# A change to a kernel

A Trainium2 kernel in raw Bass. Each change is traced through the code before it is run; then its result is given, and at the end why.

## The inputs

From the reference program:

~~~python
kernel_name = 'mk_adaln_ffn_d1_seqx_r2_6d4edf'
~~~

The reference program's inputs, by name, type and shape:

~~~text
x: float32 [2, 2048, 512]
cond_64: float32 [2, 64]
mask_BxS_bf1: bool [2, 2048]
L0_cond_g_norm: float32 [512]
L0_cond_Wq: float32 [512, 1024]
L0_cond_Wkv: float32 [512, 128]
L0_cond_q_scale: float32 [64]
L0_cond_k_scale: float32 [64]
L0_cond_null_attn_bias: float32 [16]
L0_cond_w0: float32 [1, 512]
L0_cond_b0: float32 [512]
L0_cond_g0: float32 [512]
L0_cond_w1: float32 [512, 512]
L0_cond_b1: float32 [512]
L0_cond_g1: float32 [512]
L0_cond_w2: float32 [512, 16]
L0_cond_b2: float32 [16]
L0_cond_Wout: float32 [1024, 512]
L0_cond_g_out: float32 [512]
L0_ffn_packed_weight: int32 [65536]
L0_ffn_weight_scale: float32 [1]
L0_ffn_bias: float32 [512]
~~~

## The kernel

This version passes the check below. Parts that the changes do not touch are left out, as marked.

~~~python
from contextlib import ExitStack
import concourse.bass as bass
from concourse import mybir
from concourse.alu_op_type import AluOpType as ALU
F32 = mybir.dt.float32
F16 = mybir.dt.float16
BF16 = mybir.dt.bfloat16
I32 = mybir.dt.int32
U8 = mybir.dt.uint8
ACT = mybir.ActivationFunctionType
AX = mybir.AxisListType
P = 128
B = 2
S = 2048
D = 512
H = 16
DH = 64
KC = D // P
NT = S // P
NB = S // 512
QKW = H * DH + DH
V0 = QKW + H
PROJ = V0 + DH
REST = PROJ - H * DH
VW = DH + 1
VS = 2 * DH + 1
EPS = 1e-5
WSCALE = 64.0
UNIT = 64.0
SCORE = 8.0 / UNIT ** 2
HEADROOM = 15.0
MASKED = -30000.0
LEAD = 256
TABW = LEAD + S
TW = S
NEARER = (0, 1, 5, 9)
ROUND = 1.5 * 2.0 ** 23
HALVED = 0.5 / UNIT
LEAST = (1e-12 * WSCALE * HALVED) ** 2
HP = H // 2
BLOCKS = tuple(reversed(range(NB)))
UNITS = [(i, j) for i in BLOCKS for j in range(4 * i + 4)]
NU = len(UNITS)
RING = 10
LRING = 8
WORK = 16928
OUT_AT = 4096
LATE_AT = 12288
LAG = 6
JOIN = 15
Q_BANK = (0, 2)
REST_BANK = 4
PASSES = ((0, 0), (0, 1), (1, 0))
WHOLE_KEYS = (3,)
WHOLE = tuple(k for k, (i, j) in enumerate(UNITS) if j in WHOLE_KEYS and j < 4 * i)
POOL_LOW = tuple(k for k in range(NU) if k not in WHOLE)
SUMS = 3
SUM_TILES = (range(0, 3), range(3, 6), range(6, 8))
LATE = (0, 0, 1)
NULLS = {UNITS.index((i, 4 * i + 1)): i for i in BLOCKS}
DRAINS = {UNITS.index((i, 4 * i + 1 + q)) + LAG + LATE[q] + 1: (i, q) for i in BLOCKS for q in range(3)}
STORES = {UNITS.index((i, 4 * i + 3)) + LAG + LATE[2] + 2: i for i in BLOCKS}
def unit(k):
    i, j = UNITS[k]
    return i, j, P * max(0, j - 4 * i)
def turn(i):
    return NB - 1 - i
def sum_bank(i, q):
    return 4 + (SUMS * turn(i) + q) % 4
def since(eng, semaphore, count):
    if count > 0:
        eng.wait_ge(semaphore, count)
def steps(*phases):
    for s in range(max(at + NT + max(lag for _, lag in stages) for at, stages in phases)):
        for at, stages in phases:
            for stage, lag in stages:
                t = s - at - lag
                if 0 <= t < NT:
                    stage(t, t % 2)
def build(nc, x, cond, mask, g_norm, Wq, Wkv, q_scale, k_scale, null_bias, w0, b0, g0, w1, b1, g1,
          w2, b2, Wout, g_out, packed, w_scale, f_bias, out):
    table = nc.dram_tensor("bias_table", (H, TABW), F32, kind="Internal").ap()
    with ExitStack() as ctx:
        def sb(name, shape, dt):
            return ctx.enter_context(nc.sbuf_tensor(name, shape, dt))
        def sem(name):
            return ctx.enter_context(nc.semaphore(name))
        ps = ctx.enter_context(nc.psum_tensor("ps", [P, 8, 512], F32))
        ident = sb("ident", [P, P], F32)
        ident16 = sb("ident16", [P, P], F16)
        identb = sb("identb", [P, P], BF16)
        flip = sb("flip", [P, P], F32)
        flip16 = sb("flip16", [P, P], F16)
        pos = sb("pos", [P, NT], F32)
        ones_h = sb("ones_h", [H, P], F32)
        minus_half = sb("minus_half", [P, H + 1], F32)
        wq = sb("wq", [P, 2, KC, H * DH], F16)
        w_rest = sb("w_rest", [P, 2, KC, REST], F16)
        wout = sb("wout", [P, 2, 2 * KC, D], F16)
        gn = sb("gn", [P, KC], F32)
        gn_w = sb("gn_w", [P, KC], F32)
        ternT = sb("ternT", [P, KC, D], BF16)
        gout_b = sb("gout_b", [P, D], F32)
        fbias_b = sb("fbias_b", [P, D], F32)
        dequant = sb("dequant", [P, 1], F32)
        qs_b = sb("qs_b", [P, DH], F32)
        qk_scale = sb("qk_scale", [P, DH], F32)
        null_v = sb("null_v", [P, VW], F32)
        null_shift = sb("null_shift", [P, H], F32)
        mask8 = sb("mask8", [P, B * NT], U8)
        maskf = sb("maskf", [P, B * NT], F32)
        mask_r = sb("mask_r", [P, B * NT], F32)
        qo = sb("qo", [P, H, S // 2], F32)
        qT = qo[:, :, :].bitcast(F16)
        o_all = qo[:, :, :].rearrange("p h (t d) -> p h t d", d=DH)
        kT = sb("kT", [P, 2, S], F16)
        vals = sb("vals", [P, NT, VS], F16)
        vals_w = sb("vals_w", [P, len(WHOLE_KEYS), VW], F32)
        p_null = sb("p_null", [P, NT, H], F32)
        tab = sb("tab", [P, 2, TW], F32)
        work = sb("work", [P, WORK], F32)
        cursor = [0]
        def carve(region, *shape):
            n = 1
            for s in shape:
                n *= s
            a = region[:, cursor[0]:cursor[0] + n]
            cursor[0] += n
            if len(shape) == 2:
                return a.rearrange("p (a b) -> p a b", a=shape[0])
            if len(shape) == 3:
                return a.rearrange("p (a b c) -> p a b c", a=shape[0], b=shape[1])
            return a
        flat_tab = tab[:, :, :].rearrange("p e c -> p (e c)")
        cursor[0] = 0
        x_re = carve(flat_tab, 2, D)
        x_in = carve(flat_tab, 2, D)
        xn = x_in
        xhl = carve(flat_tab, 2, D).bitcast(F16).rearrange("p u (a n) -> p u a n", a=2)
        xT = carve(flat_tab, 2, KC * P).bitcast(F16).rearrange("p u (a c r) -> p u a c r", a=2, r=P)
        cursor[0] = 0
        rest = carve(work, 2, REST)
        sq = carve(work, QKW)
        kn = carve(work, 2, DH)
        khl = carve(work, 2, 2 * DH).bitcast(F16).rearrange("p a (f w) -> p a f w", w=DH)
        assert cursor[0] <= OUT_AT
        cursor[0] = LATE_AT
        qn = carve(work, 2, H * DH)
        qhl = carve(work, 2, H * DH).bitcast(F16).rearrange("p a (h w) -> p a h w", w=P)
        assert cursor[0] <= WORK
        def q_part(u, low):
            first = qhl[:, u, 0, 0:1]
            return bass.AP(first.tensor, first.offset + (DH if low else 0),
                           [first.ap[0], [2 * P, HP], [DH if low else 3 * DH, 2], [1, DH]])
        cursor[0] = 0
        probs = carve(work, RING, 1024).rearrange("p r (e c) -> p r e c", e=2)
        low = carve(work, LRING, 512).bitcast(F16).rearrange("p r (e c) -> p r e c", e=2)
        high = probs.bitcast(BF16).rearrange("p r e (c two) -> p r e c two", two=2)[:, :, :, :, 1]
        assert NU % RING == 0 and NU % LRING == 0
        null_tmp = carve(work, 2, 8 * VW).rearrange("p u (t d) -> p u t d", t=8)
        o_part = carve(work, 8, VW)
        o_sum = carve(work, 2, 8 * DH).rearrange("p u (t d) -> p u t d", t=8)
        assert cursor[0] <= WORK
        stats = sb("stats", [P, 2, 6], F32)
        mv = sb("mv", [P, 2, 2], F32)
        ve = sb("ve", [P, 2, 1], F32)
        rstd = sb("rstd", [P, 2, 1], F32)
        ss = sb("ss", [P, 2, H + 1], F32)
        root = sb("root", [P, 2, H + 1], F32)
        least = sb("least", [P, H + 1], F32)
        near = sb("near", [P, H + 1], F32)
        quot = sb("quot", [P, H + 1], F32)
        twice = sb("twice", [P, H + 1], F32)
        rinv = sb("rinv", [P, 2, H + 1], F32)
        rec = sb("rec", [P, 2, 8], F32)
        cursor[0] = OUT_AT
        o_hl = carve(work, 2, H * DH).bitcast(F16).rearrange("p u (a n) -> p u a n", a=2)
        oT = carve(work, 2, H * DH).bitcast(F16).rearrange("p u (a c r) -> p u a c r", a=2, r=P)
        y = carve(work, 2, D)
        xb = carve(work, 2, D)
        yq = carve(work, 2, D // 2).bitcast(BF16)
        yT = carve(work, 2, D // 2).bitcast(BF16).rearrange("p u (c r) -> p u c r", c=KC)
        o_fin = carve(work, 2, D)
        assert cursor[0] <= LATE_AT
        amax = sb("amax", [P, 1], F32)
        amx = sb("amx", [P, 2, 1], F32)
        arec = sb("arec", [P, 1], F32)
        ascale = sb("ascale", [P, 1], F32)
        rowscale = sb("rowscale", [P, NT], F32)
        flat = qo[:, :, :].rearrange("p h s -> p (h s)")
        cursor[0] = 0
        w1_sb = carve(flat, KC, D)
        w2_sb = carve(flat, KC, H)
        w0_b, b0_b, g0_b, b1_b, g1_b = (carve(flat, D) for _ in range(5))
        hid_e = carve(flat, 2, 2, D + 1)
        hid = hid_e[:, :, :, 0:D]
        hid_q = carve(flat, 2, D // 2 + 1).bitcast(BF16)
        hid_g = carve(flat, 2, 2, D)
        hid_s = carve(flat, 2, 2, D)
        hidT = carve(flat, 2, 2, D).rearrange("p l u (c r) -> p l u c r", c=KC)
        nk_b, nk_w, nk_n = (carve(flat, DH) for _ in range(3))
        assert cursor[0] <= H * S // 2
        cursor[0] = 0
        wq_in = carve(work, KC * H * DH)
        wout_in = [carve(work, KC * D) for _ in range(2)]
        null_prod = carve(work, H * DH)
# ... lines 207 to 241 left out
        M = [{n: sem(f"m{l}_{n}") for n in ("h", "q", "rstd", "g", "s", "T", "Tc", "mm")}
# ... lines 243 to 265 left out
        CB = 2 * NU
        passed = sem("passed")
        def alone(eng):
            eng.sem_inc(passed, 1)
        SPLIT_Q = {5 + 3 * c: c for c in range(KC)}
        SPLIT_O = {6 + 3 * c: c for c in range(KC)}
        block = ctx.enter_context(nc.Block())
        @block.sync
        def _(sp):
            sp.sem_inc(tab_ld, 16)
            def bc(a):
                return a.partition_broadcast(P)
# ... lines 278 to 301 left out
            def batch(b):
                def load_x(t, u):
                    since(sp, b_xTl, NT * b + t - 1)
                    alone(sp)
                    sp.dma_start(x_in[:, u, :], x[b, t * P:(t + 1) * P, :]).then_inc(x_ld[u], 16)
                    if b == 0 and t == 7:
                        sp.wait_ge(bias_done, 1)
                        alone(sp)
                        sp.dma_start(table, bias_t).then_inc(table_stored, 16)
                def turn_x(t, u):
                    g = NT * b + t
                    sp.wait_ge(b_xTl, g + 1)
                    for n in range(3):
                        since(sp, b_proj[n], g - 1)
                    sp.dma_start_transpose(xT[:, u, :, :, :].rearrange("p a c r -> p (a c) r"),
                                           xhl[:, u, :, :].rearrange("p a n -> p (a n)")).then_inc(b_xd[u], 16)
                def turn_q(t, u):
                    g = NT * b + t
                    if t == 0 and b:
                        sp.wait_ge(c_low, NT * b)
                    elif t == 0:
                        sp.wait_ge(M[1]["mm"], NT)
                    sp.wait_ge(b_lo, g + 1)
                    sp.dma_start_transpose(qT[:, :, t * P:(t + 1) * P],
                                           qhl[:, u, :, :].rearrange("p h w -> p (h w)")).then_inc(b_qd[u], 16)
                def attend():
                    sp.wait_ge(table_stored, 16)
                    for n in range(3):
                        sp.wait_ge(b_proj[n], NT * (b + 1))
                    with sp.Fori(0, HP) as hp:
                        for i in BLOCKS:
                            k = UNITS.index((i, 4 * i + 3))
                            sp.wait_ge(biased, (b * HP + hp - 1) * NU + k + 1 + CB)
                            sp.wait_ge(tab_ld, 16 * ((b * HP + hp) * NB + turn(i)) + 16)
                            alone(sp)
                            src = bass.AP(table.tensor, hp * (2 * TABW) + 1 + P + 512 * i, [[1, P], [TABW, 2], [1, 512]])
                            sp.dma_start(tab[:, :, 512 * i:512 * i + 512], src).then_inc(tab_ld, 16)
                    sp.wait_ge(expd, (b + 1) * HP * NU)
                    alone(sp)
                def reload_x(t, u):
                    sp.wait_ge(c_xb, NT * b + t + 1)
                    alone(sp)
                    sp.dma_start(x_re[:, u, :], x[b, (NT - 1 - t) * P:(NT - t) * P, :]).then_inc(c_xr[u], 16)
                def turn_o(t, u):
                    g = NT * b + t
                    if t == 0:
                        sp.wait_ge(pv_done, (b + 1) * HP * NU + RING)
                    sp.wait_ge(c_low, g + 1)
                    sp.wait_ge(c_z, g + 1)
                    sp.dma_start_transpose(oT[:, u, :, :, :].rearrange("p a c r -> p (a c) r"),
                                           o_hl[:, u, :, :].rearrange("p a n -> p (a n)")).then_inc(c_Td[u], 16)
                def turn_y(t, u):
                    g = NT * b + t
                    sp.wait_ge(c_yq, g + 1 + 1)
                    sp.wait_ge(c_f, g + 1)
                    sp.dma_start_transpose(yT[:, u, :, :], yq[:, u, :]).then_inc(c_yTd[u], 16)
# ... lines 358 to 366 left out
        def _(pool):
# ... lines 368 to 390 left out
            def m_gain(layer):
                def f(t, u):
                    s = M[layer]
                    if layer == 0:
                        since(pool, ld_in, 16 * 3)
                    else:
                        since(pool, ld_mid, 16 * 2)
                    pool.wait_ge(s["h"], t + 1)
                    since(pool, s["s"], t - 1)
                    pool.tensor_tensor(hid_g[:, layer, u, :], hid[:, layer, u, :], (g0_b, g1_b)[layer],
                                       ALU.mult).then_inc(s["g"], 1)
                return f
            def m_power(layer):
                def f(t, u):
                    s = M[layer]
                    pool.wait_ge(s["q"], t + 1)
                    since(pool, s["s"], t - 1)
                    pool.tensor_tensor(m_rstd[:, layer, u, :], m_var[:, layer, u, :], minus_half[:, 0:1], ALU.pow
                                       ).then_inc(s["rstd"], 1)
                return f
# ... lines 411 to 440 left out
            def batch(b):
                def b_power(t, u):
                    pool.wait_ge(b_ve, NT * b + t + 1)
                    pool.tensor_tensor(rstd[:, u, :], ve[:, u, :], minus_half[:, 0:1],
                                       ALU.pow).then_inc(b_rstd, 1)
                def b_klow(t, u):
                    pool.wait_ge(b_khi, NT * b + t + 1)
                    pool.tensor_tensor(khl[:, u, 2:4, :], kn[:, u, :].unsqueeze(1).to_broadcast([P, 2, DH]),
                                       khl[:, u, 0:2, :], ALU.subtract).then_inc(b_klo, 1)
                def b_low(t, u):
                    pool.wait_ge(b_hi, NT * b + t + 1)
                    pool.tensor_tensor(q_part(u, 1), qn[:, u, :].rearrange("p (g e d) -> p g e d", e=2, d=DH),
                                       q_part(u, 0), ALU.subtract).then_inc(b_lo, 1)
                def b_xlow(t, u):
                    pool.wait_ge(b_xTh, NT * b + t + 1)
                    pool.tensor_tensor(xhl[:, u, 1, :], xn[:, u, :], xhl[:, u, 0, :], ALU.subtract).then_inc(b_xTl, 1)
                project = [(b_xlow, 1), (b_low, 5), (b_power, 0), (b_klow, 4)]
                def low_part(hp, k):
                    n = (b * HP + hp) * NU + k
                    i, j, c0 = unit(k)
                    r = k % RING
                    pool.wait_ge(expd, n + 1)
                    pool.wait_ge(pv_done, n + 1 + RING - LRING)
                    pool.tensor_tensor(low[:, k % LRING, :, c0:512], probs[:, r, :, c0:512], high[:, r, :, c0:512],
                                       ALU.subtract).then_inc(low_pool, 1)
                def attend():
                    pool.wait_ge(b_pn, b + 1)
                    alone(pool)
                    with pool.Fori(0, HP) as hp:
                        for k in POOL_LOW:
                            low_part(hp, k)
                def o_lows(t, u):
                    tile = NT - 1 - t
                    pool.wait_ge(c_high, NT * b + t + 1)
                    pool.tensor_tensor(o_hl[:, u, 1, :].rearrange("p (h d) -> p h d", d=DH),
                                       o_all[:, :, tile, :],
                                       o_hl[:, u, 0, :].rearrange("p (h d) -> p h d", d=DH), ALU.subtract
                                       ).then_inc(c_low, 1)
                def c_power(t, u):
                    pool.wait_ge(c_ve, NT * b + t + 1)
                    pool.wait_ge(c_as, NT * b + t + 1)
                    pool.tensor_tensor(rstd[:, u, :], ve[:, u, :], minus_half[:, 0:1],
                                       ALU.pow).then_inc(c_rstd, 1)
                def c_resid(t, u):
                    if t == 0:
                        pool.wait_ge(pv_done, (b + 1) * HP * NU + RING)
                    pool.wait_ge(c_xr[u], 8 * (NT * b + t - u) + 16)
                    pool.wait_ge(c_fin, NT * b + t + 1)
                    pool.tensor_tensor(xb[:, u, :], x_re[:, u, :], fbias_b[:, :], ALU.add).then_inc(c_xb, 1)
# ... lines 490 to 498 left out
        def _(act):
# ... lines 500 to 504 left out
            def m_square(layer):
                def f(t, u):
                    s = M[layer]
                    act.wait_ge(s["h"], t + 1)
                    since(act, s["rstd"], t - 1)
                    since(act, s["q"], t)
                    act.activation(hid_q[:, layer, 0:D + 1], hid_e[:, layer, u, :], ACT.Square, scale=D ** -0.5,
                                   accum_out=m_var[:, layer, u, :]).then_inc(s["q"], 1)
                return f
            def m_silu(layer):
                def f(t, u):
                    s = M[layer]
                    act.wait_ge(s["g"], t + 1)
                    act.wait_ge(s["rstd"], t + 1)
                    since(act, s["T"], t - 1)
                    act.activation(hid_s[:, layer, u, :], hid_g[:, layer, u, :], ACT.Silu,
                                   scale=m_rstd[:, layer, u, :]).then_inc(s["s"], 1)
                return f
            def m_copy(layer):
                def f(t, u):
                    s = M[layer]
                    act.wait_ge(s["T"], t + 1)
                    since(act, s["mm"], t - 1)
                    act.copy(hidT[:, layer, u, :, :], ps[:, layer, :].rearrange("p (c r) -> p c r", c=KC)
                             ).then_inc(s["Tc"], 1)
                return f
# ... lines 531 to 550 left out
            def batch(b):
                def b_xhigh(t, u):
                    g = NT * b + t
                    act.wait_ge(b_xn, g + 1 + 2)
                    since(act, b_xd[u], 16 * (g // 2))
                    act.copy(xhl[:, u, 0, :], xn[:, u, :]).then_inc(b_xTh, 1)
                def b_rest(t, u):
                    g = NT * b + t
                    act.wait_ge(b_kn, g + 1)
                    act.wait_ge(b_vT, g + 1)
                    act.wait_ge(b_snd, g + 1)
                    act.wait_ge(b_proj[2], g + 1)
                    act.copy(rest[:, u, :], ps[:, REST_BANK, 0:REST]).then_inc(b_qc, 1)
                def b_ksquare(t, u):
                    g = NT * b + t
                    act.wait_ge(b_qc, g + 1)
                    act.wait_ge(b_ss, g + 1)
                    act.activation(sq[:, H * DH:QKW], rest[:, u, 0:DH], ACT.Square, scale=HALVED).then_inc(b_sq, 1)
                def b_square(t, u):
                    g = NT * b + t
                    for n in range(2):
                        act.wait_ge(b_proj[n], g + 1)
                    act.wait_ge(b_ss, g + 1)
                    act.activation(sq[:, 0:H * DH].rearrange("p (a c) -> p a c", a=2), ps[:, Q_BANK[u]:Q_BANK[u] + 2, :],
                                   ACT.Square, scale=HALVED).then_inc(b_sq, 1)
                def b_rootof(t, u):
                    g = NT * b + t
                    act.wait_ge(b_ss, g + 1 + 1)
                    act.wait_ge(b_rinv, g + 1)
                    act.activation(root[:, u, :], ss[:, u, :], ACT.Sqrt).then_inc(b_root, 1)
                def b_high(t, u):
                    g = NT * b + t
                    act.wait_ge(b_qn, g + 1 + 2)
                    since(act, b_qd[u], 16 * (g // 2))
                    act.copy(q_part(u, 0), qn[:, u, :].rearrange("p (g e d) -> p g e d", e=2, d=DH)
                             ).then_inc(b_hi, 1)
                def b_khigh(t, u):
                    g = NT * b + t
                    act.wait_ge(b_kn, g + 1 + 2)
                    act.wait_ge(b_turned, g + 1)
                    act.copy(khl[:, u, 0:2, :], kn[:, u, :].unsqueeze(1).to_broadcast([P, 2, DH])).then_inc(b_khi, 1)
                def b_keys(t, u):
                    act.wait_ge(b_turned, NT * b + t + 1 + 2)
                    act.copy(kT[:, :, t * P:(t + 1) * P], ps[:, 7, 0:2 * P].rearrange("p (a r) -> p a r", r=P)
                             ).then_inc(b_cd, 1)
                def b_vhigh(t, u):
# ... lines 597 to 599 left out
                    act.wait_ge(b_vT, g + 1 + 2)
                    if t in WHOLE_KEYS:
                        at = vals_w[:, WHOLE_KEYS.index(t), :]
                        act.activation(at[:, 0:DH], ps[:, 7, 2 * P:2 * P + DH], ACT.Copy, scale=mask_r[:, g:g + 1]
                                       ).then_inc(b_vw, 1)
# ... lines 605 to 609 left out
                def exps(hp, k):
                    n = (b * HP + hp) * NU + k
                    i, j, c0 = unit(k)
                    act.wait_ge(biased, n + 1 + CB)
                    act.activation(probs[:, k % RING, :, c0:512], probs[:, k % RING, :, c0:512], ACT.Exp
                                   ).then_inc(expd, 1)
                def null_part(hp, i):
                    m = (b * HP + hp) * NB + turn(i)
                    act.wait_ge(o_added, 3 * m + 3)
                    for t in range(8):
                        last = act.activation(null_tmp[:, i % 2, t, :], null_v[:, :], ACT.Copy,
                                              scale=p_null[:, 4 * i + t // 2, bass.ds(2 * hp + t % 2, 1)])
                    last.then_inc(null_ready, 1)
                def store_o(hp, i):
                    m = (b * HP + hp) * NB + turn(i)
                    act.wait_ge(o_rec, m + 2)
                    act.wait_ge(o_added, 3 * m + 3 + 6)
                    for t in range(8):
                        last = act.activation(o_all[:, bass.ds(2 * hp + t % 2, 1), 4 * i + t // 2, :].squeeze(1),
                                              o_sum[:, i % 2, t, :], ACT.Copy, scale=rec[:, i % 2, t:t + 1])
                    last.then_inc(o_stored, 1)
                def heads(hp, first):
                    for k in range(NU):
                        exps(hp, k)
                        if k in NULLS:
                            null_part(hp, NULLS[k])
                        if k in STORES:
                            store_o(hp, STORES[k])
                        if not first and k + NU in STORES:
                            store_o(hp - 1, STORES[k + NU])
                def attend():
                    act.wait_ge(b_sall, b + 1)
                    act.activation(p_null[:, :, :], p_null[:, :, :], ACT.Exp).then_inc(b_pn, 1)
                    heads(0, True)
                    with act.Fori(1, HP) as hp:
                        heads(hp, False)
                    store_o(HP - 1, BLOCKS[-2])
                    act.wait_ge(o_stored, (b + 1) * HP * NB + 2 - 1)
                    act.wait_ge(pv_done, (b + 1) * HP * NU + RING - (RING - 4))
                def store_last(t, u):
                    if t:
                        return
                    store_o(HP - 1, BLOCKS[-1])
                    act.wait_ge(o_stored, (b + 1) * HP * NB + 2)
                def o_highs(t, u):
                    since(act, c_Td[u], 16 * ((NT * b + t) // 2))
                    act.copy(o_hl[:, u, 0, :].rearrange("p (h d) -> p h d", d=DH),
                             o_all[:, :, NT - 1 - t, :]).then_inc(c_high, 1)
                def store(t, u):
                    act.wait_ge(c_fin, NT * b + t + 1 + 2)
                    act.dma_start(out[b, (NT - 1 - t) * P:(NT - t) * P, :], o_fin[:, u, :]).then_inc(c_out[u], 16)
# ... lines 661 to 671 left out
        def _(dve):
# ... lines 673 to 676 left out
            def centred(vector, k):
                dve.tensor_reduce(v_mean[:, k:k + 1], vector, AX.X, ALU.add).then_inc(centre, 1)
                dve.wait_ge(centre, 3 * k + 1)
                dve.tensor_scalar(v_mean[:, k:k + 1], v_mean[:, k:k + 1], -1.0 / D, None, ALU.mult).then_inc(centre, 1)
                dve.wait_ge(centre, 3 * k + 2)
                dve.tensor_scalar(vector, vector, v_mean[:, k:k + 1], None, ALU.add).then_inc(centre, 1)
# ... lines 683 to 687 left out
            def w1_means():
                dve.wait_ge(ld_w1, 16)
                dve.tensor_reduce(w_mean[:, :], w1_sb, AX.X, ALU.add).then_inc(w_sums, 1)
                dve.wait_ge(w_sums, 1)
                dve.tensor_scalar(w_mean[:, :], w_mean[:, :], -1.0 / D, None, ALU.mult).then_inc(w_sums, 1)
            def ternary_weights():
                dve.wait_ge(ld_tern, 16)
                for s in range(KC):
                    dve.tensor_scalar(tern_i[:, s, :], packed_sb, 2 * s, 3, ALU.logical_shift_right,
                                      ALU.bitwise_and).then_inc(tern_chain, 1)
                dve.wait_ge(tern_chain, KC)
                dve.tensor_scalar(tern, tern_i, 1.0, None, ALU.subtract).then_inc(tern_ready, 1)
            def small_setup():
                dve.wait_ge(ld_small, 16 * 7)
                dve.tensor_tensor(qk_scale[:, :], qk_scale[:, :], qs_b[:, :], ALU.mult).then_inc(setup_chain, 1)
                dve.tensor_tensor(nk_w, nk_b, nk_b, ALU.mult).then_inc(setup_chain, 1)
                dve.wait_ge(setup_chain, 2)
                dve.tensor_reduce(qk_abs[:, :], qk_scale[:, :], AX.X, ALU.max, apply_absolute_value=True
                                  ).then_inc(setup_chain, 1)
                dve.tensor_reduce(nk_ss[:, :], nk_w, AX.X, ALU.add).then_inc(setup_chain, 1)
                dve.wait_ge(setup_chain, 4)
                dve.tensor_scalar(nk_sm[:, :], nk_ss[:, :], 1e-24, UNIT ** -2, ALU.max, ALU.mult
                                  ).then_inc(null_done, 1)
            def null_key():
                dve.wait_ge(null_rs, 1)
                dve.scalar_tensor_tensor(out=nk_n, in0=nk_b, scalar=nk_r[:, 0:1],
                                         in1=qk_scale[:, :], op0=ALU.mult, op1=ALU.mult).then_inc(setup_chain, 1)
                dve.tensor_scalar(dequant[:, :], ws_b[:, :], 1.0 / 127.0, None, ALU.mult).then_inc(setup_chain, 1)
                dve.wait_ge(ld_gain, 16)
                dve.tensor_scalar(gn_w[:, :], gn[:, :], WSCALE, None, ALU.mult).then_inc(w_gain, 1)
                dve.wait_ge(tern_turned, 1)
                for k in range(2):
                    dve.tensor_copy(ternT[:, 2 * k:2 * k + 2, :],
                                    ps[:, 4 + k, :].bitcast(BF16).rearrange("p (c n) -> p c n", c=2)
                                    ).then_inc(tern_copied, 1)
            def second_vector():
                dve.wait_ge(ld_mid, 16 * 2)
                centred(b1_b, 2)
                dve.wait_ge(centre, 9)
# ... lines 727 to 743 left out
            def null_sum(t, u):
                if t in SPLIT_Q:
                    c = SPLIT_Q[t]
                    dve.wait_ge(wn_prod, c + 1)
                    dve.tensor_reduce(w_null[:, c * H:(c + 1) * H], null_prod.rearrange("p (h d) -> p h d", d=DH),
                                      AX.X, ALU.add).then_inc(wn_sum, 1)
            def m_hidden(layer):
                def f(t, u):
                    s = M[layer]
                    since(dve, s["g"], t - 1)
                    since(dve, s["q"], t - 1)
                    if layer == 0:
                        dve.scalar_tensor_tensor(out=hid[:, 0, u, :], in0=w0_b, scalar=pos[:, t:t + 1], in1=b0_b,
                                                 op0=ALU.mult, op1=ALU.add).then_inc(s["h"], 1)
                    else:
                        dve.wait_ge(M[0]["mm"], t + 1)
                        dve.tensor_tensor(hid[:, 1, u, :], ps[:, 2 + u, :], b1_b, ALU.add).then_inc(s["h"], 1)
                return f
            def m_bias(t, u):
                dve.wait_ge(M[1]["mm"], t + 1)
                dve.tensor_scalar(bias_t[:, t * P + LEAD:(t + 1) * P + LEAD], ps[0:H, 4 + t % 2, 0:P], b2_c[:, 0:1],
                                  None, ALU.add).then_inc(bias_row, 1)
            def m_setup(t, u):
                if t < 4:
                    (w1_means, second_vector, lambda: (ternary_weights(), small_setup()), null_key)[t]()
            def m_most(t, u):
                dve.wait_ge(bias_row, t + 1)
                dve.tensor_reduce(bmaxs[:, t:t + 1], bias_t[:, t * P + LEAD:(t + 1) * P + LEAD], AX.X, ALU.max
                                  ).then_inc(bias_most, 1)
            def mask_turned(t, u):
                if t == 5:
                    dve.wait_ge(ld_mask, 16)
                    dve.tensor_scalar(maskf[:, :], mask8[:, :], 1.0 / WSCALE, None, ALU.mult).then_inc(mask_ready, 1)
                if t == 7:
                    dve.wait_ge(mask_mm, 1)
                    dve.tensor_copy(mask_r[:, :], ps[:, 6, 64:64 + B * NT]).then_inc(mask_ready, 1)
                    dve.wait_ge(mask_ready, 2)
            def bias_shift(t, u):
                if t != NT - 1:
                    return
                dve.wait_ge(bias_most, NT)
                dve.tensor_reduce(bmax[:, :], bmaxs[:, :], AX.X, ALU.max).then_inc(bias_chain, 1)
                dve.wait_ge(bias_chain, 1)
                dve.tensor_tensor(bmax2[:, :], bmax[:, :], nb_c[:, :], ALU.max).then_inc(bias_chain, 1)
                dve.wait_ge(bias_chain, 2)
                dve.scalar_tensor_tensor(out=bmax[:, :], in0=qk_abs[0:H, :], scalar=8.0, in1=bmax2[:, :],
# ... lines 790 to 796 left out
            def null_shifted(t, u):
                if t != NT - 1:
                    return
                dve.wait_ge(shift_mm, 1)
                dve.tensor_tensor(null_shift[:, :], ps[:, 6, 0:H], nb_b[:, :], ALU.add).then_inc(null_shift_ok, 1)
            network = [(m_bias, 4), (m_hidden(0), 0), (m_setup, 0), (m_hidden(1), 2), (w_low, 0), (null_sum, 0),
                       (mask_turned, 0), (m_most, 4), (bias_shift, 5), (null_shifted, 7)]
            def batch(b):
                def ones(t, u):
                    if t == 0:
                        dve.tensor_scalar(vals[:, :, DH:VW].rearrange("p t o -> p (t o)"),
                                          mask_r[:, b * NT:(b + 1) * NT], WSCALE, None, ALU.mult).then_inc(ones_set, 1)
                def b_stat(t, u):
                    g = NT * b + t
                    dve.wait_ge(x_ld[u], 8 * (g - u) + 16)
                    dve.bn_stats(stats[:, u, :], x_in[:, u, :]).then_inc(b_st, 1)
                    dve.wait_ge(b_st, g + 1)
                    alone(dve)
                    dve.bn_aggr(mv[:, u, :], stats[:, u, :]).then_inc(b_mv, 1)
                    dve.wait_ge(b_mv, g + 1)
                    dve.tensor_scalar(ve[:, u, :], mv[:, u, 1:2], EPS, None, ALU.add).then_inc(b_ve, 1)
                def b_norm(t, u):
                    g = NT * b + t
                    dve.wait_ge(b_rstd, g + 1)
                    dve.tensor_scalar(xn[:, u, :], x_in[:, u, :], mv[:, u, 0:1], rstd[:, u, :],
                                      ALU.subtract, ALU.mult).then_inc(b_xn, 1)
                def b_sum(t, u):
                    g = NT * b + t
                    dve.wait_ge(b_sq, 2 * g + 2)
                    dve.wait_ge(b_rinv, g + 1)
                    dve.tensor_reduce(ss[:, u, :], sq.rearrange("p (h d) -> p h d", d=DH), AX.X, ALU.add
                                      ).then_inc(b_sr, 1)
                def b_least(t, u):
                    dve.wait_ge(b_sr, NT * b + t + 1)
                    dve.tensor_tensor(ss[:, u, :], ss[:, u, :], least[:, :], ALU.max).then_inc(b_ss, 1)
                def b_lengths(t, u):
                    g = NT * b + t
# ... lines 834 to 845 left out
                def b_unit(t, u):
                    g = NT * b + t
                    dve.wait_ge(b_rinv, g + 1 + 2)
                    since(dve, b_lo, g - 1)
                    dve.tensor_tensor(qn[:, u, :].rearrange("p (h d) -> p h d", d=DH),
                                      ps[:, Q_BANK[u]:Q_BANK[u] + 2, :].rearrange("p a (h d) -> p (a h) d", d=DH),
                                      rinv[:, u, 0:H].unsqueeze(2).to_broadcast([P, H, DH]), ALU.mult
                                      ).then_inc(b_qn, 1)
                def b_key(t, u):
                    g = NT * b + t
                    dve.wait_ge(b_rinv, g + 1 + 2)
                    dve.wait_ge(b_qc, g + 1)
                    since(dve, b_klo, g - 1)
                    dve.scalar_tensor_tensor(out=kn[:, u, :], in0=rest[:, u, 0:DH], scalar=rinv[:, u, H:H + 1],
                                             in1=qk_scale[:, :], op0=ALU.mult, op1=ALU.mult).then_inc(b_kn, 1)
                def b_null(t, u):
                    dve.wait_ge(b_rinv, NT * b + t + 1 + 2)
                    dve.tensor_tensor(p_null[:, t, :], rest[:, u, DH:DH + H], rinv[:, u, 0:H], ALU.mult).then_inc(b_snd, 1)
                def b_values(t, u):
                    g = NT * b + t
                    v = ps[:, 7, 2 * P:2 * P + DH]
                    dve.wait_ge(b_vh, g + 1 + 1)
                    dve.scalar_tensor_tensor(out=vals[:, t, VW:VS], in0=v,
                                             scalar=mask_r[:, g:g + 1],
                                             in1=vals[:, t, 0:DH], op0=ALU.mult,
                                             op1=ALU.subtract).then_inc(b_vl, 1)
                project = [(ones, 3), (b_norm, 1), (b_null, 5), (b_lengths, 4), (b_values, 4), (b_unit, 4), (b_stat, 0),
                           (b_sum, 3), (b_key, 4), (b_least, 3)]
                def bias(hp, k):
                    n = (b * HP + hp) * NU + k
                    i, j, c0 = unit(k)
                    if i == BLOCKS[0] and j in NEARER:
                        dve.wait_ge(tab_ld, 16 * ((b * HP + hp) * NB + NEARER.index(j) + 1) + 16)
                    dve.wait_ge(scored, n + 1)
                    dve.wait_ge(pv_done, n + 1)
# ... lines 881 to 885 left out
                def drain(hp, i, q):
                    m = (b * HP + hp) * NB + turn(i)
                    if q == 2:
                        dve.wait_ge(pv_done, (b * HP + hp) * NU + UNITS.index((i, 4 * i + 3)) + 1 + RING)
                    else:
                        dve.wait_ge(summed, 2 * m + q + 1)
# ... lines 892 to 905 left out
                def heads(hp, first):
                    for k in range(NU):
                        if k in DRAINS:
                            drain(hp, *DRAINS[k])
                        if not first and k + NU in DRAINS:
                            drain(hp - 1, *DRAINS[k + NU])
                        bias(hp, k)
                def attend():
                    dve.wait_ge(null_shift_ok, 1)
                    dve.wait_ge(b_snd, NT * (b + 1) + 2)
                    dve.scalar_tensor_tensor(out=p_null[:, :, :], in0=p_null[:, :, :], scalar=SCORE,
                                             in1=null_shift[:, :].unsqueeze(1).to_broadcast([P, NT, H]),
                                             op0=ALU.mult, op1=ALU.add).then_inc(b_sall, 1)
                    for u in range(2):
                        dve.wait_ge(c_out[u], 16 * (NT // 2) * b + 16)
                    heads(0, True)
                    with dve.Fori(1, HP) as hp:
                        heads(hp, False)
                    for k in sorted(DRAINS):
                        if k >= NU:
                            drain(HP - 1, *DRAINS[k])
                def c_stat(t, u):
                    g = NT * b + t
                    dve.wait_ge(c_z, g + 1 + 2)
                    dve.bn_stats(stats[:, u, :], ps[:, 2 + u, :]).then_inc(c_st, 1)
                    dve.wait_ge(c_st, g + 1)
                    alone(dve)
                    dve.bn_aggr(mv[:, u, :], stats[:, u, :]).then_inc(c_mv, 1)
                    dve.wait_ge(c_mv, g + 1)
                    dve.tensor_scalar(ve[:, u, :], mv[:, u, 1:2], EPS * WSCALE ** 2, None, ALU.add
                                      ).then_inc(c_ve, 1)
                def c_norm(t, u):
                    g = NT * b + t
                    dve.wait_ge(c_mv, g + 1)
                    since(dve, c_yq, g)
                    dve.scalar_tensor_tensor(out=y[:, u, :], in0=ps[:, 2 + u, :], scalar=mv[:, u, 0:1], in1=gout_b[:, :],
                                             op0=ALU.subtract, op1=ALU.mult).then_inc(c_zn, 1)
                def c_quant(t, u):
                    g = NT * b + t
                    dve.wait_ge(c_zn, g + 1 + 2)
                    dve.tensor_reduce(amax[:, :], y[:, u, :], AX.X, ALU.max, apply_absolute_value=True
                                      ).then_inc(c_am, 1)
                    dve.wait_ge(c_am, g + 1)
                    dve.wait_ge(c_rstd, g + 1)
                    dve.tensor_scalar(amx[:, u, :], amax[:, :], rstd[:, u, :], 1e-5, ALU.mult, ALU.max).then_inc(c_amx, 1)
                    dve.wait_ge(c_amx, g + 1)
                    dve.reciprocal(arec[:, :], amx[:, u, :]).then_inc(c_rec, 1)
# ... lines 953 to 959 left out
                    dve.wait_ge(c_y1, g + 1 + 2)
                    dve.tensor_scalar(y[:, u, :], y[:, u, :], -128.0, ROUND, ALU.max, ALU.add).then_inc(c_y2, 1)
                    dve.wait_ge(c_y2, g + 1)
                    since(dve, c_yTd[u], 16 * (g // 2))
                    dve.tensor_scalar(yq[:, u, :], y[:, u, :], ROUND, None, ALU.subtract).then_inc(c_yq, 1)
                def c_final(t, u):
                    g = NT * b + t
                    dve.wait_ge(c_f, g + 1 + 2)
                    dve.wait_ge(c_xb, g + 1 + 2)
                    dve.wait_ge(c_rs, g + 1)
                    dve.wait_ge(c_out[u], 8 * (g - u) + 16)
                    dve.scalar_tensor_tensor(out=o_fin[:, u, :], in0=ps[:, 5 + u, :],
                                             scalar=rowscale[:, t:t + 1], in1=xb[:, u, :],
                                             op0=ALU.mult, op1=ALU.add).then_inc(c_fin, 1)
# ... lines 974 to 982 left out
        def _(pe):
# ... lines 984 to 986 left out
            def m_turn(layer):
                def f(t, u):
                    s = M[layer]
                    pe.wait_ge(s["s"], t + 1)
                    since(pe, s["Tc"], t)
                    for c in range(KC):
                        last = pe.transpose(ps[:, layer, c * P:(c + 1) * P],
                                            hid_s[:, layer, u, c * P:(c + 1) * P], ident[:, :])
                    last.then_inc(s["T"], 1)
                return f
            def m_first(t, u):
                if t == 0:
                    pe.wait_ge(w_centred, KC)
                pe.wait_ge(M[0]["Tc"], t + 1)
                since(pe, M[1]["h"], t - 1)
                for c in range(KC):
                    last = pe.matmul(ps[:, 2 + u, :], hidT[:, 0, u, c, :], w1_sb[:, c, :], start=c == 0,
                                     stop=c == KC - 1)
                last.then_inc(M[0]["mm"], 1)
            def m_ternary(t, u):
                if t == 2:
                    pe.wait_ge(tern_ready, 1)
                    for c in range(KC):
                        for s in range(KC):
                            at = (c % 2) * D + s * P
                            last = pe.transpose(ps[:, 4 + c // 2, :].bitcast(BF16)[:, at:at + P],
                                                tern[:, s, c * P:(c + 1) * P], identb[:, :])
                    last.then_inc(tern_turned, 1)
            def m_second(t, u):
                if t == 0:
                    pe.wait_ge(tern_copied, 2)
                    pe.wait_ge(ld_w2, 16)
                pe.wait_ge(M[1]["Tc"], t + 1)
                since(pe, bias_row, t - 1)
                for c in range(KC):
                    last = pe.matmul(ps[0:H, 4 + u, 0:P], w2_sb[:, c, :], hidT[:, 1, u, c, :], start=c == 0,
                                     stop=c == KC - 1)
                last.then_inc(M[1]["mm"], 1)
            def mask_turned(t, u):
                if t == 6:
                    pe.wait_ge(mask_ready, 1)
                    pe.matmul(ps[:, 6, 64:64 + B * NT], flip[:, :], maskf[:, :], start=True, stop=True).then_inc(mask_mm, 1)
            def shift_spread(t, u):
                if t == NT - 1:
                    pe.wait_ge(bias_chain, 5)
                    pe.matmul(ps[:, 6, 0:H], ones_h[:, :], diag[:, :], start=True, stop=True).then_inc(shift_mm, 1)
            network = [(m_first, 2), (m_turn(1), 3), (m_turn(0), 1), (m_ternary, 0), (m_second, 3), (mask_turned, 0),
                       (shift_spread, 6)]
            def batch(b):
                def b_project(*columns):
                    def f(t, u):
                        g = NT * b + t
                        if g == 0:
                            pe.wait_ge(wq_low, KC)
                            pe.wait_ge(wo_low, 2 * KC)
                            pe.wait_ge(rest_done, 1)
                        pe.wait_ge(b_xd[u], 16 * (g // 2 + 1))
                        for n in columns:
                            w = (512, 512, REST)[n]
                            if n == 2:
                                since(pe, b_qc, g)
                            else:
                                pe.wait_ge(b_qn, g + 1)
                            if g == 0:
                                pe.wait_ge(*((M[0]["Tc"], NT), (M[1]["Tc"], NT), (bias_row, NT - 1))[n])
                            elif g == 1 and n < 2:
                                pe.wait_ge(M[1]["h"], NT)
                            elif t == 1 and n < 2:
                                pe.wait_ge(c_zn, NT * b + 2)
                            bank = REST_BANK if n == 2 else Q_BANK[u] + n
                            for k, (rows, cols) in enumerate(PASSES):
                                for c in range(KC):
                                    right = wq[:, cols, c, 512 * n:512 * n + w] if n < 2 else w_rest[:, cols, c, :]
                                    last = pe.matmul(ps[:, bank, 0:w], xT[:, u, rows, c, :], right,
                                                     start=k == c == 0, stop=k == len(PASSES) - 1 and c == KC - 1)
                            last.then_inc(b_proj[n], 1)
                    return f
                def b_turn_k(t, u):
                    g = NT * b + t
                    pe.wait_ge(b_klo, g + 1)
                    pe.wait_ge(b_cd, g + 1)
                    pe.wait_ge(b_vl, g + 1 + min(t + 2, NT) - t)
                    for a in range(2):
                        last = pe.matmul(ps[:, 7, a * P:(a + 1) * P],
                                         khl[:, u, 2 * a:2 * a + 2, :].rearrange("p a d -> p (a d)"),
                                         flip16[:, :], start=True, stop=True)
                    last.then_inc(b_turned, 1)
                def b_turn_v(t, u):
                    g = NT * b + t
                    pe.wait_ge(b_qc, g + 1)
                    pe.wait_ge(b_vl, g + 1)
                    since(pe, b_cd, g)
                    pe.matmul(ps[:, 7, 2 * P:2 * P + DH], flip[:, :], rest[:, u, DH + H:REST], start=True, stop=True).then_inc(b_vT, 1)
                project = [(b_project(2), 3), (b_project(1), 3), (b_turn_v, 4), (b_project(0), 3), (b_turn_k, 5)]
                def full(hp, k, start):
                    i, j, c0 = unit(k)
                    for e in range(2):
                        last = pe.matmul(ps[:, 2 * (k % 2) + e, c0:512], kT[:, 0, j * P:(j + 1) * P],
                                         qT[:, 2 * hp + e, 512 * i + c0:512 * i + 512], start=start, stop=not start)
                    return last
                def halves(hp, k, start):
                    i, j, c0 = unit(k)
                    for e in range(2):
                        last = pe.matmul(ps[:, 2 * (k % 2) + e, c0:512], kT[e * DH:(e + 1) * DH, 1, j * P:(j + 1) * P],
                                         qT[e * DH:(e + 1) * DH, 2 * hp + e, 512 * i + c0:512 * i + 512],
                                         start=start, stop=not start, tile_position=(e * DH, 0))
                    return last
                def score_two(hp, k):
                    n = (b * HP + hp) * NU + k
                    pe.wait_ge(biased, n - 1 + CB)
                    full(hp, k, True)
                    halves(hp, k, False).then_inc(scored, 1)
                    pe.wait_ge(biased, n + CB)
                    halves(hp, k + 1, True)
                    full(hp, k + 1, False).then_inc(scored, 1)
                def weigh(hp, k, q):
                    n = (b * HP + hp) * NU + k
                    i, j, c0 = unit(k)
                    m = (b * HP + hp) * NB + turn(i)
                    tiles = [t for t in SUM_TILES[q] if t // 2 >= j - 4 * i]
                    if not tiles:
                        return
                    rings = (k % RING, k % LRING)
                    if j == 0:
                        pe.wait_ge(o_added, 3 * m + q + 3)
                    pe.wait_ge(expd, n + 1)
                    if k in WHOLE:
                        for t in tiles:
                            last = pe.matmul(
                                ps[:, sum_bank(i, q), (t % SUMS) * VS:(t % SUMS) * VS + VW],
                                probs[:, rings[0], t % 2, (t // 2) * P:(t // 2 + 1) * P],
                                vals_w[:, WHOLE_KEYS.index(j), :], start=False, stop=False, skip_group_check=True)
                        if q == 2:
                            last.then_inc(pv_done, 1)
                        return
                    for part, parts in enumerate((high, low)):
                        if part:
                            pe.wait_ge(low_pool, (b * HP + hp) * len(POOL_LOW) + POOL_LOW.index(k) + 1)
                        for t in tiles:
                            s, e = t // 2, t % 2
                            w = (VS, VW)[part]
                            last = pe.matmul(
                                ps[:, sum_bank(i, q), (t % SUMS) * VS:(t % SUMS) * VS + w],
                                parts[:, rings[part], e, s * P:(s + 1) * P], vals[:, j, 0:w],
                                start=(part == 0 and j == 0 and t % SUMS == 0),
                                stop=(part == 1 and j == 4 * i + s), skip_group_check=True)
                    if q == 2:
                        last.then_inc(pv_done, 1)
                    elif j == 4 * i + 1 + q:
                        last.then_inc(summed, 1)
                def weigh_slot(hp, s):
                    for late, qs in ((1, (2,)), (0, (0, 1))):
                        k = s - LAG - late
                        for q in qs:
                            if 0 <= k < NU:
                                weigh(hp, k, q)
                            elif k < 0 and hp:
                                weigh(hp - 1, k + NU, q)
                def attend():
                    pe.wait_ge(b_cd, NT * (b + 1) + 1)
                    pe.wait_ge(b_vl, NT * (b + 1) + 1)
                    pe.wait_ge(ones_set, b + 1)
                    pe.wait_ge(b_vw, 2 * len(WHOLE_KEYS) * (b + 1))
                    pe.wait_ge(b_pn, b + 1)
                    for u in range(2):
                        pe.wait_ge(b_qd[u], 16 * (NT // 2) * (b + 1))
                    for hp in range(HP):
                        for k in range(0, NU, 2):
                            score_two(hp, k)
                            weigh_slot(hp, k)
                            weigh_slot(hp, k + 1)
                    for k in range(NU, NU + LAG + 1):
                        weigh_slot(HP - 1, k)
                def c_project(t, u):
                    g = NT * b + t
                    pe.wait_ge(c_Td[u], 16 * (g // 2 + 1))
                    pe.wait_ge(c_zn, g + 1)
                    for k, (rows, cols) in enumerate(PASSES):
                        for c in range(2 * KC):
                            last = pe.matmul(ps[:, 2 + u, :], oT[:, u, rows, c, :], wout[:, cols, c, :],
                                             start=k == c == 0, stop=k == len(PASSES) - 1 and c == 2 * KC - 1)
                    last.then_inc(c_z, 1)
                def c_ternary(t, u):
                    g = NT * b + t
                    pe.wait_ge(c_yTd[u], 16 * (g // 2 + 1))
                    pe.wait_ge(c_fin, g + 1)
                    for c in range(KC):
                        last = pe.matmul(ps[:, 5 + u, :], yT[:, u, c, :], ternT[:, c, :], start=c == 0,
                                         stop=c == KC - 1)
                    last.then_inc(c_f, 1)
                return project, attend, [(c_ternary, 5), (c_project, 2)]
            project0, attend0, output0 = batch(0)
            project1, attend1, output1 = batch(1)
            steps((0, network), (JOIN, project0))
            attend0()
            steps((0, output0), (JOIN, project1))
            attend1()
            steps((0, output1))
_INS = ["x", "cond_64", "mask_BxS_bf1", "L0_cond_g_norm", "L0_cond_Wq", "L0_cond_Wkv", "L0_cond_q_scale",
        "L0_cond_k_scale", "L0_cond_null_attn_bias", "L0_cond_w0", "L0_cond_b0", "L0_cond_g0",
        "L0_cond_w1", "L0_cond_b1", "L0_cond_g1", "L0_cond_w2", "L0_cond_b2", "L0_cond_Wout",
        "L0_cond_g_out", "L0_ffn_packed_weight", "L0_ffn_weight_scale", "L0_ffn_bias"]
def kernel(**inputs):
    import numpy as np
    import concourse.bacc as bacc
    from concourse.bass_utils import run_bass_kernel_spmd
    nc = bacc.Bacc("TRN2", target_bir_lowering=False, num_devices=1)
    arrays, args = {}, []
    for name in _INS:
        a = np.ascontiguousarray(inputs[name])
        if a.dtype == np.bool_:
            a = a.view(np.uint8)
        arrays[f"in_{name}"] = a
        args.append(nc.dram_tensor(f"in_{name}", a.shape, mybir.dt.from_np(a.dtype), kind="ExternalInput").ap())
    args.append(nc.dram_tensor("out_x", (B, S, D), F32, kind="ExternalOutput").ap())
    build(nc, *args)
    r = run_bass_kernel_spmd(nc, [arrays], core_ids=[0])
    return r.results[0]["out_x"]
~~~

## The check

Each version is built for the chip and then run in the instruction-level simulator with its race detector on. The run must end, and the outputs must be finite and agree with the reference within bounds. A version can fail by a data race, a semaphore race, a deadlock, NaN or inf, wrong values, a read of memory that it has not written, or a refusal by the build. The simulator fills memory that was never written with NaN and refuses most reads of bytes that still belong to an earlier tile.

## Change 1, to the kernel above

~~~diff
--- before.py
+++ after.py
@@ -1,3 +1,4 @@
+import itertools
 from contextlib import ExitStack
 import concourse.bass as bass
 from concourse import mybir
@@ -51,14 +52,16 @@
 Q_BANK = (0, 2)
 REST_BANK = 4
 PASSES = ((0, 0), (0, 1), (1, 0))
-WHOLE_KEYS = (3,)
+WHOLE_KEYS = (2, 8)
 WHOLE = tuple(k for k, (i, j) in enumerate(UNITS) if j in WHOLE_KEYS and j < 4 * i)
 POOL_LOW = tuple(k for k in range(NU) if k not in WHOLE)
 SUMS = 3
 SUM_TILES = (range(0, 3), range(3, 6), range(6, 8))
-LATE = (0, 0, 1)
+LATE = (0, 1, 2)
 NULLS = {UNITS.index((i, 4 * i + 1)): i for i in BLOCKS}
-DRAINS = {UNITS.index((i, 4 * i + 1 + q)) + LAG + LATE[q] + 1: (i, q) for i in BLOCKS for q in range(3)}
+DRAINS = {}
+for i, q in itertools.product(BLOCKS, range(3)):
+    DRAINS[max([UNITS.index((i, 4 * i + 1 + q)) + LAG + LATE[q] + 1] + [slot + 1 for slot in DRAINS])] = (i, q)
 STORES = {UNITS.index((i, 4 * i + 3)) + LAG + LATE[2] + 2: i for i in BLOCKS}
 def unit(k):
     i, j = UNITS[k]
@@ -1135,13 +1138,12 @@
                     elif j == 4 * i + 1 + q:
                         last.then_inc(summed, 1)
                 def weigh_slot(hp, s):
-                    for late, qs in ((1, (2,)), (0, (0, 1))):
-                        k = s - LAG - late
-                        for q in qs:
-                            if 0 <= k < NU:
-                                weigh(hp, k, q)
-                            elif k < 0 and hp:
-                                weigh(hp - 1, k + NU, q)
+                    for q in reversed(range(3)):
+                        k = s - LAG - LATE[q]
+                        if 0 <= k < NU:
+                            weigh(hp, k, q)
+                        elif k < 0 and hp:
+                            weigh(hp - 1, k + NU, q)
                 def attend():
                     pe.wait_ge(b_cd, NT * (b + 1) + 1)
                     pe.wait_ge(b_vl, NT * (b + 1) + 1)
@@ -1155,7 +1157,7 @@
                             score_two(hp, k)
                             weigh_slot(hp, k)
                             weigh_slot(hp, k + 1)
-                    for k in range(NU, NU + LAG + 1):
+                    for k in range(NU, NU + LAG + LATE[2]):
                         weigh_slot(HP - 1, k)
                 def c_project(t, u):
                     g = NT * b + t
~~~

### Trace

1. The diff, in order.
 - `itertools` is imported.
 - `WHOLE_KEYS` goes from `(3,)` to `(2, 8)`. That resizes `vals_w` and alters `WHOLE`, `POOL_LOW`, the `low_pool` counts and the `b_vw` total.
 - `LATE` becomes `(0, 1, 2)`, which moves `DRAINS`, `STORES` and the PE slots.
 - `DRAINS` is built by a loop that pushes colliding slots later.
 - `weigh_slot` runs q = 2, 1, 0, each with its own lag. It touches banks 4..7, `summed`, `pv_done` and `o_added`.
 - The PE tail becomes `range(NU, NU + LAG + LATE[2])`.

2. Constants. Blocks 3, 2, 1, 0 hold units 0-15, 16-27, 28-35 and 36-39, so NU = 40. Whole units need `j < 4 * i`: block 3 gives 2 and 8, block 2 gives 18 (j = 8 is not below 8), block 1 gives 30 and block 0 none. Every one has c0 = 0 and j different from 0, so the `start` matmul and the `o_added` wait at j == 0 stay in the ordinary path. The `summed` increment and `stop` sit at j >= 4i and are not skipped.

3. Is `vals_w` filled for both keys? `b_vhigh` tests `t in WHOLE_KEYS` and writes `vals_w[:, WHOLE_KEYS.index(t), :]`. PE reads the same index for j and waits for `b_vw` at `2 * len(WHOLE_KEYS) * (b + 1)`, now 4 and 8. One increment per key is printed. The second, which would cover column DH, is in left-out lines, so it is not judged. The printed activation takes its input from bank 7 ahead of later ACT work, and neither t = 2 nor t = 8 changes that.

4. Can batch 1 overwrite `vals_w` too early? ACT leaves `attend` only after `pv_done >= (b+1)*HP*NU + 4`. With the initial RING = 10 that means units 0..33 of the last head pair are complete. The last whole reads are unit 30 for key 2 and unit 8 for key 8. Both are covered.

5. `low` indexing. PE waits for `POOL_LOW.index(k) + 1` on the same list that Pool walks with `for k in POOL_LOW`. With 36 entries per head pair the counts agree. A whole unit leaves its `low` slot unused. Slot reuse needs unit n-8 done through `pv_done >= n + 3`.

6. Space. `vals_w` grows by 65 * 4 = 260 bytes. The printed tensors are: `work` 67712, `qo` 65536, `wq` 16384, `wout` 16384, `tab` 16384, `kT` 8192, `vals` 4128, `ternT` 4096, `gout_b` plus `fbias_b` 4096, `w_rest` 2304, `p_null` 1024, `vals_w` 520, and about 4500 in small ones. That comes to roughly 211300 of about 212800. More small tensors sit in left-out lines, so the total cannot be formed. The growth is small, but some doubt stays.

7. `DRAINS` by hand. Block 3: 13+7 = 20, 14+8 = 22, 15+9 = 24. Block 2: 32, 34, 36. Block 1: 40, 42, 44. Block 0: the raw value 44 collides and is lifted to 45, then 46 and 48. That is twelve distinct, increasing keys. In the next head pair, keys 40..48 act at k = 0, 2, 4, 5, 6, 8, before that head's own 20. After the last pair the tail walks `sorted(DRAINS)`. The order is g = 3m + q throughout.

8. Does each drain find its sum finished without a cycle? PE finishes q0 of unit 13 in slot 19, q1 of 14 in slot 21 and q2 of 15 in slot 23. DVE drains before `bias` 20, 22 and 24. Slots 18 and 19 follow the scoring of 18 and 19, which needs biases only through 17. The middle block gives 31, 33, 35 against 32, 34, 36. Block 1 gives 39, 41, 43 against 40, 42, 44. Block 0 gives 43, 45, 47 against 45, 46, 48. An even key D needs slot D-1, which lies in PE's group D-2, ahead of any need for bias D. `summed` rises q0 then q1 per block, with block 1's q1 in slot 41 before block 0's q0 in 43. This matches `2 * m + q + 1`.

9. Bank reuse. The bank is 4 + g % 4, and `o_added >= 3m + q + 3` with an initial 6 (read from `store_o`'s `3 * m + 3 + 6`) means drain g-4 is done.
 - Head start: q0 in slot 6 needs (1,2) at DVE 4; q1 in slot 7 needs (0,0) at 5; q2 in slot 8 needs (0,1) at 6.
 - Block 2: slots 22, 23, 24 need DVE 8, 20, 22.
 - Block 1: slots 34, 35, 36 need 24, 32, 34.
 - Block 0: slots 42, 43, 44 need 36, 40, 42.

 Each drain comes earlier and depends only on earlier PE slots. Two engines never share a bank here.

10. Is RING = 10 still deep enough with q2 two slots late? `bias` n needs unit n-10, finished in slot n-2, whose group precedes scoring of n's pair. Pool's `low_part` for u needs u-8, done in slot u, while `weigh` of u starts in slot u+6. No cycle forms.

 Does `pv_done` still release a whole slot? For a unit k, q0 runs in slot k+6, q1 in k+7 and q2 in k+8. The Trainium skill's tensor page says MATMULs start and complete in program order, so the q2 increment covers the earlier reads.

11. ACT side. `STORES` is 25, 37, 45 and 49. Drain q2 comes at DVE 24, 36, 44 and 48, so each store follows `exps` one unit later. `null_part` at 13, 25, 33 and 37 needs the block two turns back drained: DVE 4, 8, 24 and 36. At 25 and 37 the null part precedes the store, and both waits are already reachable. Slots 45 and 49 become 5 and 9 of the next pair. The last two are issued by `store_o(HP - 1, ...)` and `store_last`. How `drain` guards `rec` and `o_sum` is in left-out lines.

12. Tail. `range(40, 48)` ends with slot 47, where q2 has k = 39. That is the final `pv_done`, so `pv_done` reaches HP*NU + 10 and `turn_o` can go. `o_hl` covers floats 4096..6143, which are `probs` slots 4 and 5, used last by units 34 and 35. The ACT wait covers only through 33. What closes the gap is `store_o(HP - 1, BLOCKS[-2])`, which waits for drain (1,2), and that drain waits for `pv_done` of unit 35.

13. Values. A whole unit multiplies fp32 `probs` by fp32 `vals_w` into the VW columns. This replaces the split products and loses no part. `start` at t % 3 == 0 still opens each bank before its other tiles.

14. Weighing. No fault was met on the printed lines. The riskiest access is q2's late start in a reused sum bank, such as slot 24 on the bank of drain (3,1). It is closed by `pe.wait_ge(o_added, 3 * m + q + 3)` with the drain at 22. The residual doubt lies in the space total and the hidden parts of `drain` and `b_vhigh`. The forecast is that the version passes.

Verdict before the run: it passes the check (chance of passing: 84 in 100).

### Result

The version passed the check. It also gave the right result on a Trainium2 chip.

## Why change 1 passed

A near version deadlocked:

~~~text
DeadlockException: Deadlock detected!
simulate(): machine quiescent with 30 timeline(s) still parked — deadlock:
  core 0 I-11052: parked on SemWait { wait: SyncWait { sync_type: semaphore, id: 197, ant_name: Some("biased"), wait_mode: sem_ge_imm, wait_value: Some(125), wait_reg: None }, receive_overhead_ns: 29 }
  core 0 I-1280: parked on SemWait { wait: SyncWait { sync_type: semaphore, id: 198, ant_name: Some("expd"), wait_mode: sem_ge_reg, wait_value: None, wait_reg: Some("Pool_tmp_1276") }, receive_overhead_ns: 8 }
[cut]
~~~

From that version to this one:

~~~diff
--- before.py
+++ after.py
@@ -1,2 +1,3 @@
+import itertools
 from contextlib import ExitStack
 import concourse.bass as bass
@@ -59,5 +60,7 @@
 LATE = (0, 1, 2)
 NULLS = {UNITS.index((i, 4 * i + 1)): i for i in BLOCKS}
-DRAINS = {UNITS.index((i, 4 * i + 1 + q)) + LAG + LATE[q] + 1: (i, q) for i in BLOCKS for q in range(3)}
+DRAINS = {}
+for i, q in itertools.product(BLOCKS, range(3)):
+    DRAINS[max([UNITS.index((i, 4 * i + 1 + q)) + LAG + LATE[q] + 1] + [slot + 1 for slot in DRAINS])] = (i, q)
 STORES = {UNITS.index((i, 4 * i + 3)) + LAG + LATE[2] + 2: i for i in BLOCKS}
 def unit(k):
~~~

With `LATE = (0, 1, 2)`, two drains claim slot 44. `(1, 2)` gives 35 + 6 + 2 + 1 and `(0, 0)` gives 37 + 6 + 0 + 1. A dict keeps one value per key, a rule of the code's Python. The new loop's `[slot + 1 for slot in DRAINS]` lifts `(0, 0)` to 45, so all twelve drains exist, in the order of 3m + q that `o_added` and `summed` count.

The near version's comprehension let `(0, 0)` overwrite `(1, 2)`, so only eleven drains were scheduled per head pair. Its message shows a wait for `biased` at 125. With `CB` = 80, that needs 45 biased units, through k = 4 of the second head pair. There `k + NU` is 44, the very slot that lost its drain. So the Vector queue likely stopped in `drain(hp - 1, 0, 0)` before `bias`. The message does not name the engine, but the wait is `sem_ge_imm`. That fits `score_two` at n = 46, because the PE loop over `hp` is a plain Python loop. `exps` at n = 44 stands inside `act.Fori(1, HP)`, where the count depends on the loop register, as in the `sem_ge_reg` wait shown for Pool. Which wait inside `drain` held is in left-out lines. The Pool wait on `expd` is likely a follower.

Sum-bank reuse also holds: `pe.wait_ge(o_added, 3 * m + q + 3)` requires drain g - 4, and each such drain now comes early enough.

The trace in hindsight. The forecast was right. Step 7 decided it: "the raw value 44 collides and is lifted to 45". Steps 8 and 9 then checked that the shifted drains still meet `summed` and `o_added` without a cycle. Step 3's second `b_vw` increment and step 11's guards on `rec` and `o_sum` lay in left-out lines, and step 6 could not form the space total. The passing build settles the space. The passing run shows that those hidden counts did not block it, and the chip run gave the right result as well.

To carry over. When a schedule table is a dict keyed by computed slots and a lag changes, compute every key and look for collisions; then check that the moved entry still comes in the order and early enough for the semaphore counts.
